# A change to a kernel

A Trainium2 kernel in raw Bass. Each change is traced through the code before it is run; then its result is given, and at the end why.

## The inputs

From the reference program:

~~~python
kernel_name = 'mk_flamingo_gated_d2_seqx_r2_d05e49'
~~~

The reference program's inputs, by name, type and shape:

~~~text
x: float32 [2, 2048, 512]
ctx_1024: float32 [2, 77, 512]
mask_BxS2_bf0: bool [2, 77]
g_xattn: float32 [2]
g_ffn: float32 [2]
L0_xattn_W: float32 [512, 512]
L0_xattn_b: float32 [512]
L0_ffn_w_up: float32 [2048, 512]
L0_ffn_w_down: float32 [512, 2048]
L1_xattn_Wq: float32 [512, 512]
L1_xattn_bq: float32 [512]
L1_xattn_Wkv: float32 [512, 1024]
L1_xattn_bkv: float32 [1024]
L1_xattn_Wout: float32 [512, 512]
L1_xattn_bout: float32 [512]
L1_ffn_gate_w: float32 [2048, 512]
L1_ffn_up_w: float32 [2048, 512]
L1_ffn_down_w: float32 [512, 2048]
L1_ffn_s_in: float32 [1]
L1_ffn_s_in_down: float32 [1]
~~~

## The kernel

This version passes the check below. Parts that the changes do not touch are left out, as marked.

~~~python
import numpy as np
import concourse.bass as bass
from concourse import mybir
from contextlib import ExitStack
F32, F16, BF16, F8 = mybir.dt.float32, mybir.dt.float16, mybir.dt.bfloat16, mybir.dt.float8e4
U8, U16, U32 = mybir.dt.uint8, mybir.dt.uint16, mybir.dt.uint32
ALU = mybir.AluOpType
ACT = mybir.ActivationFunctionType
AX = mybir.AxisListType
P = 128
B, S, D = 2, 2048, 512
M = 77
F = 2048
KD = D // P
KF = F // P
TILES = 4
T = TILES * P
GROUPS = B * S // T
HEADS, HD = 16, 32
HC = P // HD
NC = HEADS // HC
BLOCK = 16
PIECES = F * D // (P * F)
LN_EPS, RMS_EPS = 1e-5, 1e-8
FP4_MAX, FP8_MAX = 6.0, 448.0
SHRINK = 2.0 ** -14
ROUND8 = 1.5 * 2.0 ** 20
FP4_PIECES = [(n, i) for n in range(3) for i in range(PIECES)]
QUANT_PARTS = 5
# ... lines 30 to 36 stand in the diff
UPS_A = 8
UP_AT = {T2_AT + 2 + i: i for i in range(UPS_A)}
LAG_MX, LAG_S = 1, 5
LAG_V = LAG_S + 2
LAG_ON, LAG_OT, LAG_OTL, LAG_OUT, LAG_X3 = (LAG_V + i for i in (1, 2, 3, 4, 5))
VAR4_AT = NC + NC - 1 + LAG_X3 + 1
# ... lines 43 to 50 stand in the diff
TANH_UNITS = 4
GU_AT = {TILE_AT[t] + n: 4 * t + n for t in range(TILES) for n in range(4)}
QUANT_SLOTS = [TILE_AT[t] + 4 for t in range(TILES - 1)]
UPS_AT = {0: (8,), 1: (9,), 2: (10,), 3: (11,), 5: (12, 13, 14, 15)}
# ... lines 55 to 65 left out
SLOT_Q = TILE_AT[-1] + 4
SLOT_LOAD, SLOT_STORE0, STORE1_AT = 17, SLOT_Q, LATE_OUT + 1
SLOT_STATS1, SLOT_NORM1 = SLOT_Q, SLOT_Q + 2
X4_AT = {0: (0, 1), 1: (2,), 2: (3,), 3: (4,)}
LAST_QUANT_AT = {SLOT_Q: 0, SLOT_Q + 1: 1, SLOT_Q + 3: 2, SLOT_Q + 4: 3}
DOWN4_FIRST, DOWN4_LAST = {QUANT_SLOTS[1]: 0}, {QUANT_SLOTS[2]: 1, SLOT_Q: 2}
OUT4_AT = {TILE_AT[3] + 2: 1, SLOT_Q + NC: 2}
SLOTS = SLOT_Q + NC + 1
# ... lines 74 to 83 left out
def build(nc, x, ctx_t, ctx_n, mask, gates, s_in_r, w0, w0_t, b0_c, w_up_t, w_dn_t, wq, bq_c, wkv, bk_c, mask_t,
          bv_r, wout, bout_r, gate_w, up_w, down_w, out):
    with ExitStack() as ctx:
        def sb(name, shape, dt):
            return ctx.enter_context(nc.sbuf_tensor(name, shape, dt))
        w_up = sb("w_up", [P, KD, F], F8)
        w_dn = sb("w_dn", [P, KF, D], F8)
        w_gate = sb("w_gate", [P, KD, F], BF16)
        w_gup = sb("w_gup", [P, KD, F], BF16)
        w_down = sb("w_down", [P, KF, D], BF16)
        w_q = [sb(f"w_q{i}", [P, KD, D], F16) for i in range(2)]
# ... lines 95 to 101 stand in the diff
        mx = sb("mx", [P, 2, P], BF16)
        mask_u8, mcol = sb("mask_u8", [M, B], U8), sb("mcol", [M, B], F32)
        row_one = sb("row_one", [P, P], F16)
        crow = sb("crow", [P, B, M], F16)
        row_one_b = sb("row_one_b", [P, P], BF16)
        mrow = sb("mrow", [P, B, HC, M], BF16)
        borow = sb("borow", [P, D], F16)
# ... lines 109 to 115 left out
        bq, bk, b0 = cols("bq", KD), cols("bk", KD), cols("b0", KD)
# ... lines 117 to 125 left out
        xt = [sb(f"xt{i}", [P, KD, T], F16) for i in range(2)]
        region = sb("region", [P, 2 * KF * T], F16)
        half = KF * T
        def f16_at(at, *dims):
            return region[:, at:at + dims[0] * dims[1]].rearrange("p (a b) -> p a b", a=dims[0])
        hn = [f16_at(i * 2 * F, 2, F) for i in range(2)]
        ht = [f16_at(half + i * 2 * F, 2, F).rearrange("p a (f t) -> p a f t", f=KF) for i in range(2)]
        stage_w = region[:, :].bitcast(F32)
# ... lines 134 to 152 stand in the diff
               for i in range(2)]
        stats = sb("stats", [P, 2, TILES, 6], F32)
        mv = sb("mv", [P, 2, TILES, 2], F32)
        ve, rstd = sb("ve", [P, 2, TILES], F32), sb("rstd", [P, 2, TILES], F32)
        rn, nm1, rs1, rr1 = (cols(n, TILES) for n in ("rn", "nm1", "rs1", "rr1"))
        ms, rms, rr2 = (cols(n, TILES) for n in ("ms", "rms", "rr2"))
        ssq = sb("ssq", [P, TILES, CHUNKS], F32)
        ve2, sdev = sb("ve2", [P, 2, TILES], F32), sb("sdev", [P, 2, TILES], F32)
        nm3 = sb("nm3", [P, 2, MXR], F32)
        rr3 = cols("rr3", HEADS)
        hid = sb("hid", [P, F], F32)
        pair = sb("pair", [P, 2, F], F16)
# ... lines 165 to 168 left out
        th = sb("th", [P, 2, D], F32)
        NB = F // BLOCK
# ... lines 171 to 176 left out
        kept_w = [a[:, at:at + 2 * NW].bitcast(F32) for a, at in ((flat_down, 0), (flat_down, 2 * NW), (flat_hqt, 0))]
        scale_w = [a[:, at:at + 2 * NW] for a, at in ((flat_down, 4 * NW), (flat_down, 6 * NW), (flat_hqt, 2 * NW))]
# ... lines 179 to 181 left out
        ct = xb[:, 0:2, :].rearrange("p a d -> p (a d)")[:, 0:KD * B * M].rearrange("p (k n) -> p k n", k=KD)
        et = g32[:, :, :].rearrange("p a d -> p (a d)")[:, 0:KD * B * M].rearrange("p (k n) -> p k n", k=KD)
        mask_b = xqt_rows[0:1, 2, :].bitcast(U8)[:, 0:B * M].rearrange("p (b m) -> p b m", b=B)
        w0_s = stage_w[:, 0:2048].rearrange("p (k d) -> p k d", k=KD)
        w0t_s = stage_w[:, 2048:4096].rearrange("p (k d) -> p k d", k=KD)
        wkv_s = stage_w[:, 4096:8192].rearrange("p (k d) -> p k d", k=KD)
        spare_w = spare.rearrange("p (k d) -> p k d", k=KD)
# ... lines 189 to 201 stand in the diff
        ahead = dict(stored=per["stored"])
        sm = {n: ctx.enter_context(nc.semaphore("p_" + n)) for n in names}
        sg = {n: ctx.enter_context(nc.semaphore("g_" + n)) for n in per}
        def tile_at(n, lag):
            t, c = divmod(n - lag, NC)
            return t if c == NC - 1 and 0 <= t < TILES else None
# ... lines 208 to 212 left out
        def want_ht(eng, g, t):
            want(eng, ("ht_even", "ht_odd")[t % 2], g, 32 * (t // 2 + 1))
        def want(eng, name, g, k=None):
            eng.wait_ge(sg[name], g * per[name] + (per[name] if k is None else k) + ahead.get(name, 0))
        x_g_ap = x.rearrange("b (g t p) d -> g b p t d", t=TILES // B, p=P)
        out_g_ap = out.rearrange("b (g t p) d -> g b p t d", t=TILES // B, p=P)
        block = ctx.enter_context(nc.Block())
        @block.sync
        def _(sp):
            def load(dst, src, name):
                sp.dma_start(dst, src).then_inc(sm[name], 16)
            def load_x(g):
                for b in range(B):
                    sp.dma_start(xin[:, 2 * b:2 * b + 2, :], x_g_ap[g, b]).then_inc(sg["xin"], 16)
            def chunks(w, k):
                return w.rearrange("(k p) d -> p k d", k=k)
            def load_piece(dst, n, i, m):
                name = f"loaded_piece{m % 2}"
                w = (gate_w, up_w, down_w)[n]
                if n < 2:
                    load(dst.rearrange("p (c d) -> p c d", c=TILES),
                         w.rearrange("(c p) d -> p c d", p=P)[:, TILES * i:TILES * (i + 1), :], name)
                else:
                    load(dst, w[i * P:(i + 1) * P, :], name)
            load(ct.rearrange("p k (b m) -> p k b m", b=B), ctx_t.rearrange("(k p) b m -> p k b m", p=P), "loaded_w0t")
# ... lines 238 to 240 left out
            for dst, src in ((gate_in, gates), (s_in, s_in_r), (bq, bq_c), (bk, bk_c)):
                load(dst[:, :], src, "loaded_small")
            sp.sem_inc(sg["stored"], ahead["stored"])
# ... lines 244 to 250 left out
            load(spare.rearrange("p (k d) -> p k d", k=KD), chunks(wout, KD), "loaded_o")
            for i in range(2):
                load(stage_dn[i].rearrange("p (k d) -> p k d", k=KF // 2),
                     chunks(w_dn_t, KF)[:, i * KF // 2:(i + 1) * KF // 2, :], "loaded_dn")
            sp.wait_ge(sm["ctx_psum"], 3)
            load(stage_w.rearrange("p (k f) -> p k f", k=KD), chunks(w_up_t, KD), "loaded_up")
            load_x(0)
            sp.wait_ge(sm["split"], 1)
            for m, (n, i) in enumerate(FP4_PIECES):
                if m < 2:
                    sp.wait_ge(sm["ctx_done"], 2)
# ... lines 262 to 272 stand in the diff
                if n == 2:
                    sp.dma_start_transpose(w_down[:, :, i * P:(i + 1) * P], hq[:, :]).then_inc(sm["wt_done"], 16)
                else:
                    for t in range(TILES):
                        c = TILES * i + t
                        sp.dma_start_transpose((w_gate, w_gup)[n][:, :, c * P:(c + 1) * P],
                                               hq[:, t * D:(t + 1) * D]).then_inc(sm["wt_done"], 16)
            def turn_ht(g, t):
                done = ("ht_even", "ht_odd")[t % 2]
                for i, made in enumerate(("hh", "hl")):
                    want(sp, made, g, CHUNKS * (t + 1))
                    if t >= 2 and i == 0:
                        want(sp, "dn", g, t - 1)
                    sp.dma_start_transpose(ht[i][:, t % 2], hn[i][:, t % 2]).then_inc(sg[done], 16)
            for m, (n, i) in enumerate(FP4_PIECES):
                if m < 2:
                    sp.wait_ge(sm["wmax_part"], len(FP4_PIECES) - 1 + m)
                else:
                    sp.wait_ge(sm["piece_read"], m - 1)
                load_piece(piece_in[m % 2], n, i, m)
                if m >= 2:
                    turn(m - 2)
                if m in HT_AFTER:
# ... lines 296 to 312 stand in the diff
                    want(sp, "xqt", g, 16)
                sp.dma_start_transpose(xqt[:, 2 * h:2 * h + 2].rearrange("p t k c -> p (t k) c"),
                                       hq[:, 2 * h * D:2 * (h + 1) * D]).then_inc(sg["xqt"], 16)
            def turn_h(g, t):
                want(sp, "hq", g, t + 1)
                if t:
                    want(sp, "dn4", g, t)
                sp.dma_start_transpose(hqt[:, :, :], hq[:, :]).then_inc(sg["hqt"], 16)
            def turn_last(g, a):
                want(sp, "hq", g, TILES + a)
                want(sp, "gu", g)
                sp.dma_start_transpose(last_t[:, a * KF // 2:(a + 1) * KF // 2, :],
                                       hq[:, 2 * a * D:2 * (a + 1) * D]).then_inc(sm[f"last_turn{a}"], 16)
            def turns(g, g1):
                turn_x(g, 0)
                if g1 is not None:
                    turn_ht(g1, 0)
                    turn_ht(g1, 1)
                turn_x(g, 1)
                turn_h(g, 0)
                if g1 is not None:
                    turn_ht(g1, 2)
                    turn_ht(g1, 3)
# ... lines 336 to 342 stand in the diff
                        turn_last(g, a)
            for g in range(GROUPS):
                turns(g, g + 1 if g + 1 < GROUPS else None)
            want(sp, "stored", GROUPS - 1)
        @block.gpsimd
        def _(pool):
# ... lines 349 to 355 left out
            pool.wait_ge(sm["wout_hi"], 1)
            eng.tensor_tensor(w_o[1][:, :, :], spare_w, w_o[0][:, :, :], ALU.subtract).then_inc(sm["wout_lo"], 1)
            pool.wait_ge(sm["tern_part"], 2)
            eng.tensor_tensor(wsum[:, 1:2], wsum[:, 1:2], wsum[:, 2:3], ALU.add).then_inc(sm["pool_step"], 1)
            pool.wait_ge(sm["pool_step"], 4)
            for i in (1, 0):
                if i == 0:
                    pool.wait_ge(sm["tern_part"], 3)
                eng.partition_all_reduce(red[:, i:i + 1], wsum[:, i:i + 1], P, RADD).then_inc(sm["wsum_all"], 1)
# ... lines 365 to 367 left out
            def root1(g, a):
                want(pool, "var1", g, a + 1)
                ts = slice(2 * a, 2 * a + 2)
# ... lines 371 to 375 left out
            def low3(g, m):
                want(pool, "p3", g, m + 1)
                eng.tensor_tensor(pt3[1][0:M, m % 2, :], p32[0:M, m % 2, :], pt3[0][0:M, m % 2, :],
                                  ALU.subtract).then_inc(sg["p3l"], 1)
            def low(g, s):
                t, n = divmod(s, CHUNKS)
                ns = slice(n * D, (n + 1) * D)
                want(pool, "hh", g, s + 1)
                if t >= 2 and n == 0:
                    want_ht(pool, g, t - 2)
                eng.tensor_tensor(hn[1][:, t % 2, ns], g32[:, s % 2, :], hn[0][:, t % 2, ns],
                                  ALU.subtract).then_inc(sg["hl"], 1)
            def phase_a(g3, g1):
                for n in range(STEPS):
                    if g1 is not None and n == max(STATS1_AT):
                        root1(g1, 1)
                    if g1 is not None and n == VAR2_AT:
                        want(pool, "var2", g1)
                        eng.tensor_tensor(sdev[:, :, :], ve2[:, :, :], powers[:, :, :], ALU.pow).then_inc(sg["rstd2"], 1)
                    if g3 is not None and 0 <= n - LAG_S < TILES * NC:
# ... lines 396 to 398 left out
                    if g1 is not None and n in UP_AT:
                        low(g1, UP_AT[n])
            def phase_b(g, s4):
                if s4 is not None:
                    root4(s4, 1)
                for s in range(UPS_A, UP_SLOTS):
                    low(g, s)
                    if s + 1 in POOL_MS:
                        a = POOL_MS[s + 1]
                        want(pool, "ms", g, a + 1)
                        ts = slice(2 * a, 2 * a + 2)
                        eng.tensor_tensor(rms[:, ts], ms[:, ts], powers[:, 1, ts], ALU.pow).then_inc(sg["rms"], 1)
# ... lines 411 to 416 left out
            eng.partition_all_reduce(red[:, 2:5], wmax[:, :], P, RMAX).then_inc(sm["wsum_all"], 1)
# ... lines 418 to 425 left out
        def _(act):
# ... lines 427 to 429 left out
            act.wait_ge(sm["loaded_o"], 16)
            eng.activation(w_o[0][:, :, :], spare_w, ACT.Copy).then_inc(sm["wout_hi"], 1)
            dump = w_down[:, :, :].rearrange("p k d -> p (k d)")
            act.wait_ge(sm["loaded_dn"], 2 * 16)
            for i in range(2):
                eng.activation(dump[:, i * F * KD // 2:(i + 1) * F * KD // 2], stage_dn[i], ACT.Abs,
                               accum_out=wsum[:, 1 + i:2 + i]).then_inc(sm["tern_part"], 1)
            act.wait_ge(sm["loaded_up"], 16)
            act.wait_ge(sm["tern_part"], 2)
            eng.activation(dump, stage_w, ACT.Abs, accum_out=wsum[:, 0:1]).then_inc(sm["tern_part"], 1)
            def x_hi(stage, g, t):
                want(act, f"tr{stage}", g, t + 1)
                eng.activation(xt[0][:, :, t * P:(t + 1) * P],
                               state_bank(stage, t)[:, :].rearrange("p (k t) -> p k t", k=KD),
                               ACT.Copy).then_inc(sg[f"xh{stage}"], 1)
            def stage1(g, n):
                if (u := tile1_at(n, 1)) is not None:
                    x_hi(1, g, u)
                if (u := tile1_at(n, 3)) is not None:
                    want(act, "nm1", g, u + 1)
                    eng.activation(p1[:, u % 2, :], bank[u % 2][:, 0:M], ACT.Exp, bias=nm1[:, u:u + 1],
                                   accum_out=rs1[:, u:u + 1]).then_inc(sg["ex1"], 1)
                if (u := tile1_at(n, 4)) is not None:
                    want(act, "p1t", g, u + 1)
                    eng.activation(pt1[0][:, u % 2, :], bank[u % 2][0:M, P:2 * P], ACT.Copy).then_inc(sg["p1h"], 1)
# ... lines 455 to 457 left out
            def up(g, s):
# ... lines 459 to 462 left out
                elif g:
                    want(act, "ql", g - 1)
                eng.activation(g32[:, s % 2, :], bank[s % 2][:, :], ACT.Gelu).then_inc(sg["g32"], 1)
                if t >= 2 and n == 0:
                    want_ht(act, g, t - 2)
                eng.activation(hn[0][:, t % 2, n * D:(n + 1) * D], bank[s % 2][:, :], ACT.Gelu).then_inc(sg["hh"], 1)
                want(act, "g32", g, s + 1)
                eng.activation(sq[:, :], g32[:, s % 2, :], ACT.Square,
                               accum_out=ssq[:, t, n:n + 1]).then_inc(sg["sq"], 1)
            def tanh4(g, u):
# ... lines 473 to 475 left out
                eng.activation(th[:, u % 2, :], bank[4][:, :], ACT.Tanh, scale=half_cg[:, :]).then_inc(sg["th"], 1)
            def silu4(g, u):
                want(act, "gate", g, u + 1)
                if u >= 2:
                    want(act, "hid", g, u - 1)
                eng.activation(th[:, u % 2, :], bank[4][:, :], ACT.Silu, scale=cg[:, :]).then_inc(sg["th"], 1)
# ... lines 482 to 494 stand in the diff
                if m >= 2:
                    want(act, "p3l", g, m - 1)
                eng.activation(p32[0:M, m % 2, :], bank[6 + m % 2][0:M, :], ACT.Exp, bias=mcol[:, b:b + 1])
                if m >= 2:
                    want(act, "o3", g, m - 1)
                eng.activation(pt3[0][0:M, m % 2, :], bank[6 + m % 2][0:M, :], ACT.Exp,
                               bias=mcol[:, b:b + 1]).then_inc(sg["p3"], 1)
            def attend(g, n):
                t = tile_at(n, LAG_MX)
                if t is not None:
                    want(act, "nmt", g, t + 1)
                    eng.activation(mx[0:MXR, t % 2, :], bank[5][0:MXR, 0:P],
                                   ACT.Copy).then_inc(sg["mh"], 1)
                if 0 <= n - LAG_S < TILES * NC:
                    powers_of(g, n - LAG_S)
                t = tile_at(n, LAG_OT)
                if t is not None:
# ... lines 512 to 514 left out
                    eng.activation(ot[0], bank[3][:, :].rearrange("p (k t) -> p k t", k=KD),
                                   ACT.Copy).then_inc(sg["oth"], 1)
            def load_x(g):
                want(act, "x2", g - 1)
                for b in range(B):
# ... lines 520 to 523 left out
            def phase_a(g3, g1):
                for n in range(STEPS):
                    if g1 is not None:
                        stage1(g1, n)
# ... lines 528 to 531 left out
                    if g1 is not None and n in UP_AT:
                        up(g1, UP_AT[n])
            def phase_b(g, s4):
                for s in range(SLOTS):
# ... lines 536 to 540 left out
                        load_x(g + 1)
                    for t in T3_AT.get(s, ()):
                        x_hi(3, g, t)
                    if s == SLOT_STORE0 and s4 is not None:
# ... lines 545 to 551 stand in the diff
                phase_a(g, g + 1)
                phase_b(g + 1, g)
            g = GROUPS - 1
            phase_a(g, None)
            for u in range(4 * TILES):
                silu4(g, u)
            for b in range(B):
                store(g, b)
        @block.vector
        def _(dve):
            eng = nc.vector
            steps = [0]
            def done(ins):
                steps[0] += 1
                ins.then_inc(sm["dve_step"], 1)
            def settle():
                dve.wait_ge(sm["dve_step"], steps[0])
            def split(hi, lo, src):
# ... lines 570 to 576 stand in the diff
            settle()
            dve.wait_ge(sm["pool_const"], 1)
            for at in (0, HD):
                done(eng.tensor_copy(sel[at:at + HEADS, :], ident[at:at + HEADS, at:at + HEADS]))
            done(eng.memset(row_one[0:2, :], 1.0))
            done(eng.memset(row_one_b[0:1, :], 1.0))
# ... lines 583 to 585 left out
            dve.wait_ge(sm["ctx_psum"], 1)
            for c in range(KD):
                done(eng.tensor_scalar(et[:, c, :], bank[6 + c // 2][:, 256 * (c % 2):256 * (c % 2) + B * M],
                                       b0[:, c:c + 1], None, ALU.add))
            settle()
            eng.memset(th[0:1, 0, 0:1], 0.0).then_inc(sm["ctx_done"], 1)
            dve.wait_ge(sm["ctx_psum"], 2)
            for c in range(KD):
                src = bank[2 + c // 2][:, 256 * (c % 2):256 * (c % 2) + B * M].rearrange("p (b m) -> p b m", b=B)
                split(keys0[0][:, c], keys0[1][:, c], src)
            crow2 = bank[6][0:2, 0:B * M].rearrange("p (b m) -> p b m", b=B)
            hi2 = xqt_rows[0:2, 1, 0:B * M].bitcast(F16).rearrange("p (b m) -> p b m", b=B)
            split(hi2, crow[0:2], crow2)
            settle()
            done(eng.tensor_copy(crow[0:1], hi2[0:1]))
# ... lines 601 to 603 left out
            eng.tensor_tensor(w_q[1][:, :, :], hid_w, w_q[0][:, :, :], ALU.subtract).then_inc(sm["split"], 1)
# ... lines 605 to 607 left out
            for b in range(B):
                done(eng.tensor_scalar(sq[0:M, :], x3[0:M, b, :], tg[0:M, 0:1], None, ALU.mult))
                settle()
                split(vals0[0][:, b, :], vals0[1][:, b, :], sq[0:M, :])
                settle()
            split(xqt_rows[0:2, 0, :].bitcast(F16), borow[0:2, :], x3[0:2, 3, :])
            settle()
            done(eng.tensor_copy(borow[0:1, :], xqt_rows[0:1, 0, :].bitcast(F16)))
            for h in range(HC):
                done(eng.tensor_scalar(mrow[0:1, :, h, :], mask_b, -3e38, 10.0, ALU.mult, ALU.mult))
            settle()
# ... lines 619 to 630 stand in the diff
                settle()
                heads = sq[0:M, :].rearrange("p (h e) -> p h e", h=HEADS)
                split(vals1[:, b, :, 0:HD], vals1_lo[:, b, :].rearrange("p (h e) -> p h e", h=HEADS), heads)
                settle()
            eng.memset(th[0:1, 0, 0:1], 0.0).then_inc(sm["ctx_done"], 1)
            for n, i, w, name, stages in ((1, 1, w_dn, "loaded_dn", stage_dn), (2, 0, w_up, "loaded_up", [stage_w])):
                dve.wait_ge(sm[name], 16 * len(stages))
                dve.wait_ge(sm["wsum_all"], n)
                done(eng.tensor_scalar(thr[:, i:i + 1], red[:, i:i + 1], 0.5 / (F * D), None, ALU.mult))
                done(eng.tensor_scalar(nthr[:, i:i + 1], red[:, i:i + 1], -0.5 / (F * D), None, ALU.mult))
# ... lines 641 to 645 left out
                for h, src in enumerate(stages):
                    eng.scalar_tensor_tensor(w[:, h], src, thr[:, i:i + 1], w[:, h], ALU.is_gt, ALU.subtract,
                                             saturate=False).then_inc(sm["tern_done"], 1)
            dve.wait_ge(sm["tern_done"], 3)
            dve.wait_ge(sm["wout_lo"], 1)
            def tile_stats(stage, g, src, t):
                done(eng.bn_stats(stats[:, 1 if stage == 4 else 0, t, :], src[:, t, :]))
            def norm_stats(stage, g, tiles=range(TILES)):
                s = 1 if stage == 4 else 0
                ts = slice(tiles[0], tiles[-1] + 1)
# ... lines 656 to 659 left out
                dst = ve2[:, 0, ts] if stage == 2 else ve[:, s, ts]
# ... lines 661 to 663 left out
                eng.tensor_scalar(dst, mv[:, s, ts, 1], LN_EPS, None, ALU.add).then_inc(sg[f"var{stage}"], 1)
            def norm(stage, g, src, tiles=range(TILES)):
# ... lines 666 to 678 left out
                for t in tiles:
                    eng.tensor_scalar(xn[:, t, :], src[:, t, :], mv[:, 0, t, 0:1], scale[:, t:t + 1],
                                      ALU.subtract, ALU.mult).then_inc(sg[f"xn{stage}"], 1)
            def x_lo(stage, g, t):
                want(dve, f"xh{stage}", g, t + 1)
                sl = slice(t * P, (t + 1) * P)
                eng.tensor_tensor(xt[1][:, :, sl], state_bank(stage, t)[:, :].rearrange("p (k t) -> p k t", k=KD),
                                  xt[0][:, :, sl], ALU.subtract).then_inc(sg[f"xl{stage}"], 1)
# ... lines 687 to 691 left out
            def stage1(g, n):
# ... lines 693 to 705 left out
                if (u := tile1_at(n, 4)) is not None:
                    want(dve, "p1h", g, u + 1)
                    eng.tensor_tensor(pt1[1][:, u % 2, :], bank[u % 2][0:M, P:2 * P], pt1[0][:, u % 2, :],
                                      ALU.subtract).then_inc(sg["p1l"], 1)
# ... lines 710 to 725 left out
            def mean_square(g, a):
                ts = slice(2 * a, 2 * a + 2)
# ... lines 728 to 730 left out
                eng.tensor_scalar(ms[:, ts], ms[:, ts], 1.0 / F, None, ALU.mult).then_inc(sg["ms"], 1)
# ... lines 732 to 768 left out
            def quantise(src, scale, gain, parts, last, piece=None, tiles=range(TILES)):
# ... lines 770 to 799 left out
                if 4 in parts:
# ... lines 801 to 803 left out
                    eng.tensor_tensor(hq_pairs, pairs, wide, ALU.mult).then_inc(last, 1)
            def x4(g, a):
                want(dve, "rstd4", g, a + 1)
                for t in (2 * a, 2 * a + 1):
                    done(eng.tensor_scalar(xb[:, t, :], x3[:, t, :], mv[:, 1, t, 0:1], rstd[:, 1, t:t + 1],
                                           ALU.subtract, ALU.mult))
# ... lines 810 to 813 left out
            def hidden(g, u, buf=hid):
                n = u % 4
                want(dve, "th", g, u + 1)
                eng.scalar_tensor_tensor(th[:, u % 2, :], th[:, u % 2, :], 1.0, bank[4][:, :], ALU.add,
# ... lines 818 to 820 left out
                eng.tensor_tensor(buf[:, n * D:(n + 1) * D], th[:, u % 2, :], bank[5][:, :], ALU.mult).then_inc(sg["hid"], 1)
            def hidden_whole(g, u, buf=hid):
                n = u % 4
                want(dve, "th", g, u + 1)
                want(dve, "gu", g, u + 1)
                eng.tensor_tensor(buf[:, n * D:(n + 1) * D], th[:, u % 2, :], bank[5][:, :], ALU.mult).then_inc(sg["hid"], 1)
# ... lines 827 to 839 left out
            def prepare(m, q):
                n, i = FP4_PIECES[m]
                if q == PREPS[0][1]:
                    if i == 0:
                        block_scales(kept_w[n], th[:, 0, :], th[:, 1, :], kept_w[n], scale_w[n],
# ... lines 845 to 850 left out
            def row_max(g, n):
                t, c = divmod(n, NC)
                want(dve, "sc3", g, n + 1)
                if t >= 2 and c == 0:
                    want(dve, "nmt", g, t - 1)
                eng.tensor_reduce(nm3[:, t % 2, HC * c:HC * (c + 1)], bank[4][:, 0:HC * M].rearrange("p (h m) -> p h m", h=HC),
                                  AX.X, ALU.max, negate=True).then_inc(sg["nm3"], 1)
            def attend(g, n):
                m = n - LAG_ON
                if m % 2 == 1 and 0 <= m < TILES * NC:
                    t, a = divmod(m // 2, 2)
                    hs = slice(OA * a, OA * (a + 1))
                    want(dve, "o3", g, m + 1)
                    if t and a == 0:
                        want(dve, "ott", g, t)
                    src = o_parts[a].rearrange("p (h e) -> p h e", e=HE)
                    done(eng.reciprocal(rr3[:, hs], src[:, :, HD]))
# ... lines 868 to 874 stand in the diff
                    want(dve, "nm3", g, NC * (t + 1))
                    eng.tensor_copy(nm3[:, t % 2, HD:HD + HEADS], nm3[:, t % 2, 0:HEADS]).then_inc(sg["nmc"], 1)
                t = tile_at(n, LAG_MX)
                if t is not None:
                    want(dve, "mh", g, t + 1)
                    eng.tensor_tensor(mx[HD:HD + HEADS, t % 2, :], bank[5][HD:HD + HEADS, 0:P],
                                      mx[HD:HD + HEADS, t % 2, :], ALU.subtract).then_inc(sg["ml"], 1)
                t = tile_at(n, LAG_OTL)
                if t is not None:
                    want(dve, "oth", g, t + 1)
                    eng.tensor_tensor(ot[1], bank[3][:, :].rearrange("p (k t) -> p k t", k=KD), ot[0],
                                      ALU.subtract).then_inc(sg["otl"], 1)
# ... lines 887 to 901 left out
            def phase_a(g3, g1):
                for n in range(STEPS):
                    if g3 is not None:
                        attend(g3, n)
                    if g3 and n == LATE_QUANT:
                        quant4(g3 - 1, TILES - 1, (4,))
                    if g3 and n == LATE_OUT:
                        out4(g3 - 1, TILES - 1, 3)
                    if g1 is not None:
                        stage1(g1, n)
            def phase_b(g, s4):
                if s4 is not None:
                    norm_stats(4, s4, (2, 3))
                for s in range(SLOTS):
# ... lines 916 to 931 left out
                        (hidden if GU_AT[s] < TANH_UNITS else hidden_whole)(s4, GU_AT[s])
                    if s == SLOT_STATS1 and g + 1 < GROUPS:
                        stats1(g + 1)
# ... lines 935 to 944 stand in the diff
                        for m, q in PREP_AT.get(s, []):
                            prepare(m, q)
                    if s4 is not None:
# ... lines 948 to 979 left out
            dve.wait_ge(sm["wsum_all"], 3)
# ... lines 981 to 1044 left out
        def _(pe):
            mm, tr = nc.tensor.matmul, nc.tensor.transpose
            def product(out, pairs):
                for n, (lhs, rhs) in enumerate(pairs):
                    last = mm(out, lhs, rhs, start=(n == 0), stop=(n == len(pairs) - 1))
                return last
            pe.wait_ge(sm["loaded_w0t"], 2 * 16)
            for c in range(KD):
                cs = slice(c * P, (c + 1) * P)
                last = product(bank[6 + c // 2][:, 256 * (c % 2):256 * (c % 2) + B * M],
                               [(w0t_s[:, k, cs], ct[:, k, :]) for k in range(KD)])
            last.then_inc(sm["ctx_psum"], 1)
            pe.wait_ge(sm["loaded_w0"], 16)
            pe.wait_ge(sm["ctx_done"], 1)
# ... lines 1059 to 1061 left out
            product(bank[6][0:2, 0:B * M],
                    [(b0_two[:, k, :], et[:, k, :]) for k in range(KD)]).then_inc(sm["ctx_psum"], 1)
# ... lines 1064 to 1067 left out
            for b in range(B):
                last = product(bank[4 + b][0:M, :],
                               [(ct[:, k, b * M:(b + 1) * M], wkv_s[:, k, D:2 * D]) for k in range(KD)])
            last.then_inc(sm["ctx_psum"], 1)
            pe.wait_ge(sm["tern_done"], 3)
            def x_t(stage, g, t):
# ... lines 1074 to 1080 left out
                for k in range(KD):
                    last = tr(state_bank(stage, t)[:, k * P:(k + 1) * P], xn[:, t, k * P:(k + 1) * P], ident[:, :])
                last.then_inc(sg[f"tr{stage}"], 1)
            def stage1(g, n):
                if (u := tile1_at(n, 2)) is not None:
                    b = u // 2
                    want(pe, "xl1", g, u + 1)
                    sl = slice(u * P, (u + 1) * P)
                    product(bank[u % 2][:, 0:M],
# ... lines 1090 to 1092 left out
                            + [(row_one[:, :], crow[:, b, :])]).then_inc(sg["sc1"], 1)
# ... lines 1094 to 1108 left out
            def up(g, s, halves=(0, 1)):
# ... lines 1110 to 1118 left out
                ts = slice(t * P, (t + 1) * P)
                for h in halves:
                    for k in range(h * KD // 2, (h + 1) * KD // 2):
                        for i in range(2):
                            last = mm(bank[s % 2][:, :], xt[i][:, k, ts], w_up[:, k, n * D:(n + 1) * D],
                                      start=(k == 0 and i == 0), stop=(k == KD - 1 and i == 1))
                if 1 in halves:
                    last.then_inc(sg["up"], 1)
            def down(g, t, q, first, halves=(0, 1)):
                if q == 0 and 0 in halves:
                    want_ht(pe, g, t)
# ... lines 1130 to 1133 left out
                for f in [4 * q + 2 * h + j for h in halves for j in range(2)]:
                    for i in range(2):
                        last = mm(bank[2 + t % 2][:, :], ht[i][:, t % 2, f, :], w_dn[:, f, :],
                                  start=(f == 0 and i == 0), stop=(f == KF - 1 and i == 1))
                if q == 3 and 1 in halves:
                    last.then_inc(sg["dn"], 1)
            def gate_up(g, u):
                t, n = divmod(u, 4)
                ns = slice(n * D, (n + 1) * D)
                for i, (w, read) in enumerate(((w_gate, "hg"), (w_gup, "hid"))):
                    if u:
                        if read == "hg" and (g == GROUPS - 1 or u > TANH_UNITS):
                            want(pe, "th", g, u)
# ... lines 1147 to 1152 left out
                    last = product(bank[4 + i][:, :], [(xqt[:, t, k, :], w[:, k, ns]) for k in range(KD)])
                    last.then_inc(sg["gate" if i == 0 else "gu"], 1)
# ... lines 1155 to 1158 left out
            def late_down(g, q):
                if q == 0:
                    want(pe, "qh", g + 1)
                    want(pe, "hqt", g)
                for k in range(4 * q, 4 * q + 4):
                    last = mm(bank[3][:, :], hqt[:, k, :], w_down[:, k, :], start=(k == 0), stop=(k == KF - 1))
                if q == 3:
                    last.then_inc(sg["dn4"], 1)
            def query(g, c):
                if c >= 2:
                    want(pe, "qh", g, c - 1)
                else:
                    want(pe, "x2", g, c + 3)
                cs = slice(c * P, (c + 1) * P)
                product(bank[2 + c % 2][:, :],
                        [pr for k in range(KD) for pr in ((w_q[0][:, k, cs], xt[0][:, k, :]),
                                                          (w_q[0][:, k, cs], xt[1][:, k, :]),
                                                          (w_q[1][:, k, cs], xt[0][:, k, :]))]).then_inc(sg["qp"], 1)
# ... lines 1177 to 1193 stand in the diff
                if t >= 2:
                    want(pe, "on3", g, 2 * (t - 1))
                tr(bank[5][0:MXR, 0:P], nm3[:, t % 2, :], ident[:, :]).then_inc(sg["nmt"], 1)
            def shifted_scores(g, m):
                t, c = divmod(m, NC)
                b = t // 2
                if c == 0:
                    want(pe, "ml", g, t + 1)
                if m >= 2:
                    want(pe, "p3", g, m - 1)
                elif m == 1 and g:
# ... lines 1205 to 1212 stand in the diff
                t, c = divmod(m, NC)
                b = t // 2
                want(pe, "p3l", g, m + 1)
                if c % 2 == 0 and t:
                    want(pe, "on3", g, 2 * t - 1 + c // 2)
                part = o_parts[c // 2]
                for j in range(HC):
                    h = HC * c + j
                    at = HE * (h % OA)
                    p_hi, p_lo = (a[0:M, m % 2, j * P:(j + 1) * P] for a in pt3)
                    mm(part[:, at:at + HE], p_hi, vals1[:, b, h, :], start=True, stop=False)
                    mm(part[:, at:at + HD], p_hi, vals1_lo[:, b, h * HD:(h + 1) * HD], start=False, stop=False)
                    last = mm(part[:, at:at + HE], p_lo, vals1[:, b, h, :], start=False, stop=True)
                last.then_inc(sg["o3"], 1)
            def attend(g, n):
# ... lines 1228 to 1234 stand in the diff
                if 0 <= n - LAG_V < TILES * NC:
                    weigh(g, n - LAG_V)
                t = tile_at(n, LAG_OT)
                if t is not None:
# ... lines 1239 to 1243 left out
                    for k in range(KD):
                        last = tr(bank[3][:, k * P:(k + 1) * P], on3[:, k * P:(k + 1) * P], ident[:, :])
                    last.then_inc(sg["ott"], 1)
                t = tile_at(n, LAG_OUT)
                if t is not None:
                    want(pe, "otl", g, t + 1)
                    product(bank[3][:, :],
# ... lines 1251 to 1253 left out
                            + [(row_one[:, :], borow[:, :])]).then_inc(sg["out3"], 1)
            def phase_a(g3, g1):
                for n in range(STEPS):
                    if g3 is not None:
                        attend(g3, n)
                    if g1 is not None:
                        stage1(g1, n)
                    if g3 and n in LATE_DOWN:
                        late_down(g3 - 1, LATE_DOWN.index(n))
            def phase_b(g, s4):
                for s in range(SLOTS):
# ... lines 1265 to 1268 left out
                    for kind, k, halves in FILL_AT.get(s, ()):
                        if kind == "up":
                            up(g, k, halves)
                        else:
# ... lines 1273 to 1287 stand in the diff
                phase_a(g, g + 1)
                phase_b(g + 1, g)
            g = GROUPS - 1
            phase_a(g, None)
# ... lines 1292 to 1297 left out
            for k in range(KF):
                if k % (KF // 2) == 0:
                    pe.wait_ge(sm[f"last_turn{2 * k // KF}"], 16)
                last = mm(bank[7][:, :], last_t[:, k, :], w_down[:, k, :], start=(k == 0), stop=(k == KF - 1))
            last.then_inc(sg["dn4"], 1)
def kernel(x, ctx_1024, mask_BxS2_bf0, g_xattn, g_ffn, L0_xattn_W, L0_xattn_b, L0_ffn_w_up, L0_ffn_w_down,
# ... lines 1304 to 1307 left out
    def rows(a, n):
        return np.broadcast_to(a, (n,) + a.shape)
    def by_chunk(a):
        return a.reshape(KD, P).T
    ctx_1024 = np.asarray(ctx_1024)
    bkv = np.asarray(L1_xattn_bkv)
    arrays = dict(
        x=x, ctx_t=ctx_1024.transpose(2, 0, 1), ctx_n=ctx_1024.transpose(1, 0, 2),
        mask=np.asarray(mask_BxS2_bf0)[None], mask_t=np.asarray(mask_BxS2_bf0).T,
        gates=rows(np.concatenate([np.asarray(g_xattn), np.asarray(g_ffn)]), P),
        s_in_r=rows(np.concatenate([np.asarray(L1_ffn_s_in), np.asarray(L1_ffn_s_in_down)]), P),
        w0=L0_xattn_W, w0_t=np.asarray(L0_xattn_W).T, b0_c=by_chunk(np.asarray(L0_xattn_b)),
        w_up_t=np.asarray(L0_ffn_w_up).T, w_dn_t=np.asarray(L0_ffn_w_down).T,
        wq=L1_xattn_Wq, bq_c=by_chunk(np.asarray(L1_xattn_bq)),
        wkv=L1_xattn_Wkv, bk_c=by_chunk(bkv[:D]), bv_r=rows(bkv[D:], M),
        wout=L1_xattn_Wout, bout_r=rows(np.asarray(L1_xattn_bout), 2),
# ... lines 1324 to 1330 left out
    out = nc.dram_tensor("out_x", (B, S, D), F32, kind="ExternalOutput").ap()
    build(nc, **args, out=out)
    return run_bass_kernel_spmd(nc, [ins], core_ids=[0]).results[0]["out_x"]
~~~

## The check

Each version is built for the chip and then run in the instruction-level simulator with its race detector on. The run must end, and the outputs must be finite and agree with the reference within bounds. A version can fail by a data race, a semaphore race, a deadlock, NaN or inf, wrong values, a read of memory that it has not written, or a refusal by the build. The simulator fills memory that was never written with NaN and refuses most reads of bytes that still belong to an earlier tile.

## Change 1, to the kernel above

~~~diff
--- before.py
+++ after.py
@@ -30,7 +30,7 @@
 START1 = (0, 1, 6, 7)
 STATS1_AT = {2: (2,), 3: (3,)}
 NORM1_AT = 5
-LATE_QUANT, LATE_DOWN, LATE_OUT = 0, (3, 4, 5, 6), 7
+LATE_QUANT, LATE_DOWN, LATE_OUT = 2, (4, 5, 6, 7), 8
 VAR2_AT = START1[-1] + 7
 NORM2_AT = VAR2_AT + 2
 T2_AT = NORM2_AT + 1
@@ -43,8 +43,9 @@
 X4_STEPS = {VAR4_AT + 1: (0, 1), VAR4_AT + 2: (2,), VAR4_AT + 3: (3,), VAR4_AT + 4: (4,)}
 STEPS = TILES * NC + LAG_X3
 HE = HD + 1
+PAIR_ROWS = (slice(0, P // 2), slice(P // 2, P))
 OA = HEADS // 2
-MXR = 48
+MXR = 80
 CHUNKS = F // D
 UP_SLOTS = TILES * CHUNKS
 TILE_AT = (1, 6, 11, 16)
@@ -95,7 +96,7 @@
         w_o = [sb(f"w_o{i}", [P, KD, D], F16) for i in range(2)]
         keys0 = [sb(f"keys0{i}", [P, KD, B, M], F16) for i in range(2)]
         vals0 = [sb(f"vals0{i}", [M, B, D], F16) for i in range(2)]
-        kst = sb("kst", [3 * HD, HEADS, B * M], F16)
+        keys1 = sb("keys1", [P, 2, HEADS, B * M], F16)
         vals1 = sb("vals1", [M, B, HEADS, HE], F16)
         vals1_lo = sb("vals1_lo", [M, B, D], F16)
         sel = sb("sel", [P, HEADS], BF16)
@@ -134,19 +135,16 @@
         stage_dn = [w[:, :, :].rearrange("p k f -> p (k f)").bitcast(F32) for w in (w_gate, w_gup)]
         def f32_at(at, n):
             return region[:, at:at + 2 * n].bitcast(F32)
-        qt = [region[:, i * 2 * F:i * 2 * F + F].rearrange("p (c t) -> p c t", c=NC) for i in range(2)]
-        p32 = f32_at(F, 2 * HC * P).rearrange("p (r n) -> p r n", r=2)
+        qt = region[:, F:3 * F].rearrange("p (q t) -> p q t", q=2 * NC)
+        p32 = f32_at(0, 2 * HC * P).rearrange("p (r n) -> p r n", r=2)
         pt3 = [region[:, 3 * F + i * 2 * HC * P:3 * F + (i + 1) * 2 * HC * P].rearrange("p (r n) -> p r n", r=2)
                for i in range(2)]
         xn = f32_at(half, TILES * D).rearrange("p (t d) -> p t d", t=TILES)
         on3 = f32_at(2 * half - 4 * D, D)
         ot = [region[:, 2 * half - (2 - i) * D:2 * half - (1 - i) * D].rearrange("p (k t) -> p k t", k=KD)
               for i in range(2)]
-        qs = sb("qs", [3 * HD, HEADS, T], F16)
         g32 = sb("g32", [P, 2, T], F32)
         q32 = g32
-        k_stage = [g32[:, :, :].rearrange("p a d -> p (a d)").bitcast(F16)[:, i * NC * B * M:(i + 1) * NC * B * M]
-                   .rearrange("p (c n) -> p c n", c=NC) for i in range(2)]
         sq = sb("sq", [P, T], F32)
         p1 = sq[:, 0:2 * M].rearrange("p (t m) -> p t m", t=2)
         pt1 = [sq[0:M, 2 * M + i * P:2 * M + (i + 1) * P].bitcast(F16).rearrange("p (r t) -> p r t", r=2)
@@ -189,13 +187,13 @@
         hid_w = hid[:, :].rearrange("p (k d) -> p k d", k=KD)
         bank = [ctx.enter_context(nc.psum_tensor(f"bank{i}", [P, D], F32)) for i in range(8)]
         names = ("pool_step pool_const dve_step loaded_small loaded_w0 loaded_w0t loaded_b0 loaded_kv loaded_q "
-                 "loaded_o loaded_up loaded_dn loaded_piece0 loaded_piece1 split wout_hi wout_lo ctx_psum ctx_done stacked_k tern_part tern_done wsum_all "
+                 "loaded_o loaded_up loaded_dn loaded_piece0 loaded_piece1 split wout_hi wout_lo ctx_psum ctx_done keys_hi keys_both tern_part tern_done wsum_all "
                  "wmax_part wmax_all piece_read piece_codes wt_done last_turn0 last_turn1 tanh_done").split()
         per = dict(xin=32, var1=2, var2=1, var3=1, var4=2, rstd1=2, rstd2=1, rstd3=1, rstd4=2,
                    xn1=4, xn2=4, xn3=4, tr1=4, tr2=4, tr3=4, xh1=4, xh2=4, xh3=4, xl1=4, xl2=4, xl3=4,
                    sc1=4, nm1=4, ex1=4, p1t=4, p1h=4, p1l=4, o1=4, x1=4,
                    up=16, g32=16, hh=16, hl=16, sq=16, ms=2, rms=2, ht_even=64, ht_odd=64, dn=4, x2=4,
-                   qp=4, q32=4, qh=4, ql=4, stacked0=192, stacked1=192, sc3=16, nm3=16, nmc=4, nmt=4, mh=4, ml=4,
+                   qp=4, q32=4, qh=4, ql=8, sc3=16, nm3=16, nmc=4, nmt=4, mh=4, ml=4,
                    s3=16, p3=16, p3l=16, o3=16, on3=8, ott=4, oth=4, otl=4, out3=4, x3=4,
                    xq=2, xqt=32, gu=16, th=16, gate=16, hg=TANH_UNITS, hid=16, hq=4, hqt=64, dn4=4,
                    out4=4, stored=32)
@@ -262,11 +260,6 @@
                 else:
                     sp.wait_ge(sm["wmax_part"], m - 1)
                 load_piece(piece_in[m % 2], n, i, m)
-                if m == 1:
-                    for r in range(3):
-                        for j in range(HC):
-                            sp.dma_start(kst[HD * r:HD * (r + 1), :, :].rearrange("p (c j) n -> p c j n", j=HC)[:, :, j, :],
-                                         k_stage[r % 2][HD * j:HD * (j + 1)]).then_inc(sm["stacked_k"], 16)
             def turn(m):
                 n, i = FP4_PIECES[m]
                 sp.wait_ge(sm["piece_codes"], m + 1)
@@ -296,17 +289,6 @@
                     turn_ht(0, HT_AFTER[m])
             for m in (-2, -1):
                 turn(len(FP4_PIECES) + m)
-            def stack_q(g):
-                want_ht(sp, g, 2)
-                want_ht(sp, g, 3)
-                for a in range(2):
-                    cs = slice(2 * a, 2 * a + 2)
-                    for r, made, i in ((0, "qh", 0), (1, "qh", 0), (2, "ql", 1)):
-                        want(sp, made, g, 2 * a + 2)
-                        for j in range(HC):
-                            dst = qs[HD * r:HD * (r + 1), :, :].rearrange("p (c j) t -> p c j t", j=HC)[:, cs, j, :]
-                            sp.dma_start(dst, qt[i][HD * j:HD * (j + 1), cs, :]).then_inc(sg[f"stacked{a}"], 16)
-            stack_q(0)
             def turn_x(g, h):
                 want(sp, "xq", g, h + 1)
                 if h:
@@ -336,7 +318,6 @@
                 turn_h(g, 1)
                 turn_h(g, 2)
                 if g1 is not None:
-                    stack_q(g1)
                     turn_h(g, 3)
                 else:
                     for a in range(2):
@@ -482,13 +463,16 @@
             def query(g, c):
                 want(act, "qp", g, c + 1)
                 if c >= 2:
-                    want(act, "ql", g, c - 1)
+                    want(act, "ql", g, 2 * (c - 1))
                 else:
                     want(act, "hl", g)
                 eng.activation(q32[:, c % 2, :], bank[2 + c % 2][:, :], ACT.Identity,
                                bias=bq[:, c:c + 1]).then_inc(sg["q32"], 1)
-                eng.activation(qt[0][:, c, :], bank[2 + c % 2][:, :], ACT.Identity,
-                               bias=bq[:, c:c + 1]).then_inc(sg["qh"], 1)
+                for i in range(2):
+                    rows = PAIR_ROWS[i]
+                    last = eng.activation(qt[rows, 2 * c + i, :], bank[2 + c % 2][rows, :], ACT.Identity,
+                                          bias=bq[rows, c:c + 1])
+                last.then_inc(sg["qh"], 1)
             def powers_of(g, m):
                 b = m // NC // 2
                 want(act, "s3", g, m + 1)
@@ -545,7 +529,12 @@
                         store(s4, 0)
                     if SLOT_Q <= s < SLOT_Q + NC:
                         query(g, s - SLOT_Q)
-            act.wait_ge(sm["stacked_k"], 3 * HC * 16)
+            for h in range(HEADS):
+                j = h % HC
+                act.wait_ge(sm["keys_hi"], h // HC + 1)
+                here, there = (slice(HD * n, HD * (n + 1)) for n in (j, (j + HC // 2) % HC))
+                last = eng.activation(keys1[there, 0, h, :], keys1[here, 0, h, :], ACT.Copy)
+            last.then_inc(sm["keys_both"], 1)
             phase_a(None, 0)
             phase_b(0, None)
             for g in range(GROUPS - 1):
@@ -570,7 +559,7 @@
                 done(eng.tensor_copy(hi, src))
                 settle()
                 done(eng.tensor_tensor(lo, src, hi, ALU.subtract))
-            for a in (row_one, crow, borow, mrow, row_one_b, sel, mx, nm3):
+            for a in (row_one, crow, borow, keys1, mrow, row_one_b, sel, mx, nm3):
                 done(eng.memset(a[:], 0.0))
             done(eng.memset(ones[:, :], 1.0))
             done(eng.memset(vals1[:], 1.0))
@@ -619,12 +608,19 @@
             dve.wait_ge(sm["ctx_psum"], 3)
             dve.wait_ge(sm["loaded_small"], 4 * 16)
             kt = th[:, 1, 0:B * M]
-            k_hi, k_lo = k_stage
             for c in range(NC):
                 done(eng.tensor_scalar(kt, bank[c // 2][:, 256 * (c % 2):256 * (c % 2) + B * M], bk[:, c:c + 1], HD ** -0.5,
                                        ALU.add, ALU.mult))
                 settle()
-                split(k_stage[0][:, c, :], k_stage[1][:, c, :], kt)
+                for j in range(HC):
+                    rows = slice(HD * j, HD * (j + 1))
+                    done(eng.tensor_copy(keys1[rows, 0, HC * c + j, :], kt[rows]))
+                settle()
+                eng.memset(th[0:1, 0, 0:1], 0.0).then_inc(sm["keys_hi"], 1)
+                for j in range(HC):
+                    rows = slice(HD * j, HD * (j + 1))
+                    done(eng.tensor_tensor(keys1[rows, 1, HC * c + j, :], kt[rows], keys1[rows, 0, HC * c + j, :],
+                                           ALU.subtract))
                 settle()
             for b in range(B):
                 done(eng.tensor_tensor(sq[0:M, :], bank[4 + b][0:M, :], x3[0:M, 2, :], ALU.add))
@@ -868,7 +864,7 @@
                     settle()
                     eng.tensor_tensor(on3.rearrange("p (h e) -> p h e", h=HEADS)[:, hs], src[:, :, 0:HD],
                                       rr3[:, hs].unsqueeze(2).to_broadcast([P, OA, HD]), ALU.mult).then_inc(sg["on3"], 1)
-                if n < TILES * NC:
+                if 2 <= n < TILES * NC:
                     row_max(g, n)
                 t = tile_at(n, 0)
                 if t is not None:
@@ -935,10 +931,15 @@
                     if SLOT_Q < s <= SLOT_Q + NC:
                         c = s - SLOT_Q - 1
                         want(dve, "qh", g, c + 1)
-                        eng.tensor_tensor(qt[1][:, c, :], q32[:, c % 2, :], qt[0][:, c, :],
-                                          ALU.subtract).then_inc(sg["ql"], 1)
+                        for i in range(2):
+                            here, there = PAIR_ROWS[i], PAIR_ROWS[1 - i]
+                            eng.tensor_tensor(qt[there, 2 * c + i, :], q32[here, c % 2, :], qt[here, 2 * c + i, :],
+                                              ALU.subtract).then_inc(sg["ql"], 1)
                     if s == SLOT_NORM1 and g + 1 < GROUPS:
                         norm(1, g + 1, xin, (0, 1))
+                    if s == SLOT_Q + NC - 1:
+                        row_max(g, 0)
+                        row_max(g, 1)
                     if s4 is None:
                         if s in SLOT_MS:
                             mean_square(g, SLOT_MS[s])
@@ -1177,17 +1178,19 @@
             def scores(g, n):
                 t, c = divmod(n, NC)
                 b = t // 2
-                if t == 0 and c % 2 == 0:
-                    want(pe, f"stacked{c // 2}", g)
+                if t == 0:
+                    want(pe, "ql", g, 2 * (c + 1))
                 if n == 0 and g:
                     want(pe, "hid", g - 1)
                 if n:
                     want(pe, "nm3", g, n)
-                at = bank[4]
+                at, ms = bank[4], slice(b * M, (b + 1) * M)
                 mm(at[:, 0:HC * M], row_one_b[:, :], mrow[:, b].rearrange("p h m -> p (h m)"), start=True, stop=False)
-                for j in range(HC):
-                    last = mm(at[:, j * M:(j + 1) * M], qs[:, HC * c + j, t * P:(t + 1) * P],
-                              kst[:, HC * c + j, b * M:(b + 1) * M], start=False, stop=(j == HC - 1))
+                for i in range(2):
+                    h = HC * c + 2 * i
+                    for r in range(2):
+                        last = mm(at[:, 2 * i * M:2 * (i + 1) * M], qt[:, 2 * c + i, t * P:(t + 1) * P],
+                                  keys1[:, r, h:h + 2, ms], start=False, stop=(i == 1 and r == 1))
                 last.then_inc(sg["sc3"], 1)
             def turn_max(g, t):
                 want(pe, "nmc", g, t + 1)
@@ -1205,8 +1208,9 @@
                     want(pe, "out4", g - 1, TILES - 1)
                 for j in range(HC):
                     h = HC * c + j
+                    q = qt[:, 2 * c + j // 2, t * P:(t + 1) * P]
                     last = product(bank[6 + m % 2][0:M, j * P:(j + 1) * P],
-                                   [(kst[:, h, b * M:(b + 1) * M], qs[:, h, t * P:(t + 1) * P]),
+                                   [(keys1[:, 0, h, b * M:(b + 1) * M], q), (keys1[:, 1, h, b * M:(b + 1) * M], q),
                                     (sel[0:MXR, h:h + 1].to_broadcast([MXR, M]), mx[0:MXR, t % 2, :])])
                 last.then_inc(sg["s3"], 1)
             def weigh(g, m):
@@ -1228,7 +1232,7 @@
                 t = tile_at(n, LAG_MX)
                 if t is not None:
                     turn_max(g, t)
-                if n < TILES * NC:
+                if 2 <= n < TILES * NC:
                     scores(g, n)
                 if 0 <= n - LAG_S < TILES * NC:
                     shifted_scores(g, n - LAG_S)
@@ -1273,15 +1277,19 @@
                             down(g, *divmod(k, 4), s4 is None, halves)
                     for t in T3_AT.get(s, ()):
                         x_t(3, g, t)
+                    if s == SLOT_Q + NC - 1:
+                        scores(g, 0)
                     if SLOT_Q <= s < SLOT_Q + NC:
                         if s == SLOT_Q:
                             want(pe, "xl3", g)
                         query(g, s - SLOT_Q)
+                    if s == SLOT_Q + NC - 1:
+                        scores(g, 1)
                     if s4 is not None and s in DOWN4_LAST:
                         down4(s4, DOWN4_LAST[s])
             phase_a(None, 0)
             phase_b(0, None)
-            pe.wait_ge(sm["stacked_k"], 3 * HC * 16)
+            pe.wait_ge(sm["keys_both"], 1)
             pe.wait_ge(sm["piece_codes"], len(FP4_PIECES))
             pe.wait_ge(sm["wt_done"], WT_DONE)
             for g in range(GROUPS - 1):
~~~

### Trace

1. The diff, in order.
 - Constants: `LATE_QUANT, LATE_DOWN, LATE_OUT` move from 0, (3..6), 7 to 2, (4..7), 8, so `STORE1_AT` becomes 9. `PAIR_ROWS` is new. `MXR` goes from 48 to 80, which touches `nm3`, `mx` and `sel`.
 - `kst` is replaced by `keys1` [128,2,16,154] F16, and `qs` and `k_stage` are gone.
 - In `region`, `qt` becomes `region[F:3F]` as 8 x 512, and `p32` moves to `region[0:F]`.
 - Semaphores: `stacked*` go, `keys_hi` and `keys_both` come, and `ql` goes from 4 to 8 per group.
 - SP loses the `stacked_k` DMAs and `stack_q`.
 - ACT: `query` writes two halves of 64 rows; a loop over 16 heads fills the second key copy.
 - DVE: `keys1` memset, per-head key writes, `ql` halves with a partition shift, and `row_max` 0 and 1 moved into phase_b.
 - PE: `scores` and `shifted_scores` use `qt` and `keys1`, `scores` 0 and 1 move into phase_b, and a wait becomes `keys_both`.

2. Space. `keys1` takes 2*16*154*2 = 9856 bytes per partition against 4928 for `kst`; `qs` returned 16*512*2 = 16384. `nm3` grows by 256. The total falls, so space does not bind.

3. Arithmetic of the new layout. Head j=0 in chunk c has q_hi on rows 0-31 of `qt[:, 2c]`, and q_lo goes to `there` rows 64-95. `keys1[:,0,h]` has k_hi on rows 0-31 and, by the ACT copy, on rows 64-95, since (0+2)%4 = 2. Plane 1 holds k_lo on rows 0-31. The products are hi*hi, lo*hi and hi*lo. Head j=3 has hi on 96-127 and lo on 32-63, with the copy at (3+2)%4 = 1, which is 32-63. Other rows are zero by the memset of `keys1`. Values agree.

4. `MXR` = 80. Columns 48-79 of `nm3` are zero by the memset, and `sel` rows 48-79 are zero. Rows 32-47 of `mx` are still rewritten with the low part. The added rows contribute 0.

5. Is `keys1` ready when PE reads it? `scores(0, 0)` now runs inside `phase_b(0, None)`, ahead of `pe.wait_ge(sm["keys_both"], 1)`. It first does `want(pe, "ql", g, 2)`. That increment comes from DVE, whose key writes were settled much earlier, and follows `want(dve, "qh", g, 1)`. `qh` comes from ACT, after its 16 copies in program order; the Trainium skill calls the ScalarE queue strict FIFO. All three writers are therefore covered by `ql`.

6. Do the phase_b scores deadlock? SLOT_Q = 20, so `scores(g, 0)` stands at s = 23, before `query(3)`. `ql` 2 comes from DVE slot 21 and needs `qh` 1. `hid` of g-1 needs gate_up 15 at slot 19. DVE at s = 23 does `ql` for c=2, then `row_max` 0 (`sc3` 1) and `row_max` 1 (`sc3` 2). PE's `scores(1)` wants `ql` 4, given at slot 22, and `nm3` 1. `query(3)` wants `qh` 2. No cycle forms. Bank 4 is free through `hid`.

7. `qt` against `hn`. With F = 2048, `hn[0]` = `region[0:4096]` and `hn[1]` = `region[4096:8192]`. `query` writes 2048:6144. PE waits `xl3` for the whole group before `query`. That stage normalises the result of all four `down` tiles, and each `down` waited with `want_ht`. So the transposes have read `hn` before the write.

8. The other direction: may the next group's up stage overwrite `qt` while it is still read? START1[-1] = 7, VAR2_AT = 14, NORM2_AT = 16, T2_AT = 17, so `UP_AT` is steps 19-26. `shifted_scores` m = n-5 runs to n = 20. Pool's `low(0)` at 19 writes `region[4096:4608]`, which is q=4 (c=2, i=0), last read by m=14 at n=19. It waits `hh`, hence `up`, hence a PE matmul issued after `shifted_scores(14)` in that step. `low(2)` writes q=6 after `up` 3, behind m=15 at n=20. PE matmuls complete in program order by the Trainium skill's page on TensorE. `qt` holds.

9. The same question for `p32`, now `region[0:2048]`: slot 0 is 0:1024 and slot 1 is 1024:2048. This is exactly `hn[0][:, 0]`, the tile 0 buffer. ACT's `powers_of(g, 14)` at n = 19 writes slot 0 and increments `p3` to 15. Pool's `low3(g, 14)` waits `p3` 15, reads `p32[0:M, 0, :]`, and increments `p3l` to 15. In the same ACT step `up(g1, 0)` runs `eng.activation(hn[0][:, t % 2, n * D:(n + 1) * D], ...)` with t=0, n=0, that is `region[0:512]`, inside slot 0. Does ACT wait for `p3l` 15 in between?

10. The printed waits. `powers_of(14)` itself waits `p3l` 13. `up` for s=0 takes the branch `want(act, "ql", g - 1)`, which is long satisfied. The matmul feeding it is behind PE's step 19, where `weigh(12)` waited `p3l` 13. `want_ht` applies only for t >= 2. Thus 13 is the highest `p3l` value observed on this path, while 15 is needed. Some lines at the heads of the ACT and PE `up` are left out, but the diff does not alter them.

11. Does the old layout explain why no wait stood there? `p32` was at 2048:4096, `hn[0][:, 1]`, first written by `up` s=4 at n=23. By then PE had issued `weigh(15)` at n=22, which waits `p3l` 16, and ACT's write waited for the later `up`. The move makes the overwrite four steps earlier and loses that cover.

12. Neighbours. s=1 at n=20 writes 512:1024, still slot 0, with PE having seen `p3l` 14. s=2 at n=21 writes 1024:1536, slot 1 of m=15, and needs `p3l` 16; `weigh(14)` gives 15, and an `hl` 1 wait would cover only `low3(14)`. The hazard arises for each overlapped pair of groups, from `phase_a(0, 1)` on.

13. `LATE_*` moves. Quantising at n=2 precedes `late_down` at 4, and `out4` at 8 precedes the next use of bank 3 by `ott` at n=12. These hold.

14. Weighing. The layout, the keys and the moved scores are ordered. The move of `p32` onto the tile 0 half of `hn[0]` leaves Pool's read in `low3(14)` and ACT's write in `up(0)` with no printed order. Values might survive by timing, but a race detector should report the unordered pair first. The remaining doubt is the omitted lines in `up`. The forecast is a data race.

Verdict before the run: it fails with a data race (chance of passing: 20 in 100).

### Result

The version failed with a data race.

~~~text
RaceCondition: Single-core race (core 0)
WRITE(region) without proper synchronization with prior op READ(region) which is Pool instruction #58, but this WRITE is only synchronized with Pool instructions through #56.
Prior Instruction I-548 :  PL TensorTensor wait:S[g_p3]>=15 out=[dt.float16@region_set+7168:[[16384, 77], [1, 512]]] in=[dt.float32@region_set:[[8192, 77], [1, 512]], dt.float16@region_set+6144:[[16384, 77], [1, 512]]] op=AluOpType.subtract  update:S[g_p3l]++1
Current Instruction I-1445 : ACT Activation out=[dt.float16@region_set:[[16384, 128], [1, 512]]] in=[dt.float32@bank0_set:[[512, 128], [1, 512]], 0, 1, 0] func=ActivationFunctionType.Gelu  update:S[g_hh]++1
~~~

## Trying a fix

Steps 9 to 12 found it. Pool #58 is `low3(g, 14)`, reading `p32` slot 0 behind `g_p3` 15; I-1445 is ACT's `up(0)` Gelu into `region[0:512]`. ACT needs `p3l` 15 at step 19 and 16 from step 20, covering slot 1 too.

~~~diff
--- before.py
+++ after.py
@@ -515,4 +515,6 @@
                         store(g3 - 1, 1)
                     if g1 is not None and n in UP_AT:
+                        if g3 is not None:
+                            want(act, "p3l", g3, min(n - LAG_S + 1, TILES * NC))
                         up(g1, UP_AT[n])
             def phase_b(g, s4):
~~~

The wait orders every overlapped `up` after the last `low3` on its `p32` slot. Pool's `low3(14)` and `low3(15)` need only `p3` counts that `powers_of` likely gives earlier in the same ACT step, and `low(0)` between them needs only `hh` 1, so no cycle appears. The guard leaves `phase_a(None, 0)` alone. The `qt` overwrites are covered through `s3`. Left-out lines and a fault further on remain the risk. Chance of passing: 82 in 100.

The patched version passed the check.

The pass confirms that a wait for `p3l` before each overlapped `up` orders the write behind the read, with `qt` and `p32` kept in their new places. It does not show which count each step needs. "16 from step 20" is one step early: `up` 1 still writes slot 0, so 15 suffices there, and 16 is first needed at step 21. The patched version was not run on a chip.

## Why change 1 failed

The rule that decides is the message's: a write must be synchronised with the prior read on another engine. Before the change the tile 1 half gave `p32` a later first writer, which by step 11 PE's last `weigh` ordered; the lines that place PE's `up` in `phase_a` are left out, so that order is inferred.

On a chip the harm is possible: the skill's overview says that engines run in parallel and synchronise only through semaphores, so a late Pool read would take Gelu values as exponentials. Not run on a chip.

The trace in hindsight. Steps 9 to 11 decided it.

Step 10 rested on left-out lines at the heads of `up`; the message settles that no wait there covers the read. Step 12's slot 1 hazard at n = 21 is not shown by the message, which stops at the first pair; the patched version's wait covers both slots.

To carry over. When a scratch buffer moves within a shared region, list the other accesses of its new bytes and check that each pair of which one writes is ordered, also at the steps where software-pipelined groups overlap.
